# Moving the low-part weight splits (W1 chunks 2 and 3, the W1 remainder, W2) from VectorE and GpSimd to TensorE identity matmuls with ScalarE evacuation

A Trainium2 kernel in raw Bass, reviewed for correctness before it was run.

## The reference

~~~python
import numpy as np
import jax
import jax.numpy as jnp
def _softmax(x, axis=-1):
    return jax.nn.softmax(x, axis=axis)
def _gelu(x):
    return jax.nn.gelu(x, approximate=True)
def _silu(x):
    return jax.nn.silu(x)
def _sigmoid(x):
    return jax.nn.sigmoid(x)
def _layernorm(x, axis=-1, eps=1e-05):
    m = jnp.mean(x, axis=axis, keepdims=True)
    v = jnp.var(x, axis=axis, keepdims=True)
    return (x - m) / jnp.sqrt(v + eps)
def _scatter_add(tgt, idx, src, axis=0):
    return tgt.at[idx].add(src)
def _segment_sum(src, seg, n):
    return jax.ops.segment_sum(src, seg, n)
kernel_name = 'mk_gnn_preln_d1_gnn_r8_10062d'
def setup_inputs(seed: int=0):
    np.random.seed(seed)
    _w = jnp.asarray
    def _rec_inputs():
        import jax
        import jax.numpy as jnp
        _gk = jax.random.key(seed)
        x = -0.0003713 + 1 * jax.random.normal(jax.random.fold_in(_gk, 1), (6250, 256), jnp.float32)
        _s = jax.random.randint(jax.random.fold_in(_gk, 2), (50000,), 0, 6250, jnp.int32)
        _d = jax.random.randint(jax.random.fold_in(_gk, 3), (50000,), 0, 6250, jnp.int32)
        _loop = jnp.arange(6250, dtype=jnp.int32)
        src = jnp.concatenate([_s, _d, _loop])
        dst = jnp.concatenate([_d, _s, _loop])
        _o = jnp.argsort(dst, stable=True)
        src = src[_o]
        dst = dst[_o]
        edge_attr_96 = -4.21973e-05 + 0.999841 * jax.random.normal(jax.random.fold_in(_gk, 12), (106250, 96), jnp.float32)
        return (x, src, dst, edge_attr_96)
    x, src, dst, edge_attr_96 = _rec_inputs()
    def _L0_gnn_setup():
        import jax, jax.numpy as jnp
        import numpy as np
        N_NODES = 6250
        N_EDGES = 100000
        EDGE_F = 96
        NODE_F = 256
        GLOB_F = 64
        HIDDEN = 1024
        N_GRAPHS = 8
        MLP_IN = NODE_F + 3 * EDGE_F + GLOB_F
        key = jax.random.key(seed)
        ks = jax.random.split(key, 9)
        x = jax.random.normal(ks[0], (N_NODES, NODE_F), dtype=jnp.float32)
        edge_attr = jax.random.normal(ks[1], (N_EDGES, EDGE_F), dtype=jnp.float32)
        u = jax.random.normal(ks[2], (N_GRAPHS, GLOB_F), dtype=jnp.float32)
        W1 = jax.random.normal(ks[3], (MLP_IN, HIDDEN), dtype=jnp.float32) * (1.0 / np.sqrt(MLP_IN))
        b1 = jax.random.normal(ks[4], (HIDDEN,), dtype=jnp.float32) * 0.01
        W2 = jax.random.normal(ks[5], (HIDDEN, NODE_F), dtype=jnp.float32) * (1.0 / np.sqrt(HIDDEN))
        b2 = jax.random.normal(ks[6], (NODE_F,), dtype=jnp.float32) * 0.01
        edge_index = jax.random.randint(ks[7], (2, N_EDGES), 0, N_NODES, dtype=jnp.int64 if jax.config.jax_enable_x64 else jnp.int32)
        batch = jnp.sort(jax.random.randint(ks[8], (N_NODES,), 0, N_GRAPHS, dtype=jnp.int32))
        return {'x': x, 'edge_attr': edge_attr, 'u': u, 'W1': W1, 'b1': b1, 'W2': W2, 'b2': b2, 'edge_index': edge_index, 'batch': batch}
    _L0_gnn_all = _L0_gnn_setup()
    _L0_gnn_in = {k: v for k, v in _L0_gnn_all.items() if k in ('u', 'W1', 'b1', 'W2', 'b2')}
    del _L0_gnn_all
    return {'x': x, 'src': src, 'dst': dst, 'edge_attr_96': edge_attr_96, 'L0_gnn_u': _L0_gnn_in['u'], 'L0_gnn_W1': _L0_gnn_in['W1'], 'L0_gnn_b1': _L0_gnn_in['b1'], 'L0_gnn_W2': _L0_gnn_in['W2'], 'L0_gnn_b2': _L0_gnn_in['b2']}
def reference(x, src, dst, edge_attr_96, L0_gnn_u, L0_gnn_W1, L0_gnn_b1, L0_gnn_W2, L0_gnn_b2):
    import jax
    import jax.numpy as jnp
    def _L0_gnn_ref(x, edge_attr, u, W1, b1, W2, b2, edge_index, batch):
        import jax, jax.numpy as jnp
        import numpy as np
        N_NODES = 6250
        N_EDGES = 100000
        EDGE_F = 96
        NODE_F = 256
        GLOB_F = 64
        HIDDEN = 1024
        N_GRAPHS = 8
        MLP_IN = NODE_F + 3 * EDGE_F + GLOB_F
        col = edge_index[1]
        n = x.shape[0]
        out1 = jax.ops.segment_sum(edge_attr, col, num_segments=n)
        cnt = jax.ops.segment_sum(jnp.ones((edge_attr.shape[0], 1), edge_attr.dtype), col, num_segments=n)
        out2 = jax.ops.segment_max(edge_attr, col, num_segments=n)
        out2 = jnp.where(cnt > 0, out2, jnp.zeros_like(out2))
        out3 = out1 / jnp.maximum(cnt, 1.0)
        h = jnp.concatenate([x, out1, out2, out3, u[batch]], axis=1)
        h = jax.nn.relu(h @ W1 + b1) @ W2 + b2
        return h + x
    edge_index = jnp.stack([src, dst])
    batch0 = jnp.zeros((6250,), jnp.int32)
    h = jnp.maximum(_layernorm(x, axis=-1), 0.0)
    x = x + _L0_gnn_ref(h, edge_attr_96, L0_gnn_u, L0_gnn_W1, L0_gnn_b1, L0_gnn_W2, L0_gnn_b2, edge_index, batch0)
    return x
_drawn_inputs = setup_inputs
def setup_inputs(seed=0):
    import zlib
    import numpy as np
    out = dict(_drawn_inputs(seed))
    spreads = {}
    factors = {'L0_gnn_b1': 8.0, 'L0_gnn_b2': 8.0}
    for name, (base, spread) in spreads.items():
        noise = np.random.default_rng([zlib.crc32(name.encode()), seed]).standard_normal(out[name].shape)
        drawn = base * np.exp(spread * noise) if base else spread * noise
        out[name] = jnp.asarray(drawn.astype(out[name].dtype))
    for name, factor in factors.items():
        out[name] = (out[name] * factor).astype(out[name].dtype)
    return out
~~~

## The kernel before

This version passed the check below.

Parts that the change does not touch are left out, as marked.

~~~python
import itertools
import concourse.bass as bass
from concourse import mybir
P = 128
def gnn_block(nc, x, dst, edge, u, W1, b1, W2, b2, out):
    f32, f32r, i32, bf16 = mybir.dt.float32, mybir.dt.float32r, mybir.dt.int32, mybir.dt.bfloat16
    ALU, ACT, AX = mybir.AluOpType, mybir.ActivationFunctionType, mybir.AxisListType
    N, D = x.shape
    NE, F = edge.shape
    G = u.shape[1]
    H = W1.shape[1]
    HC = H // P
    K = D + 3 * F
    assert K + G == W1.shape[0]
    KC = K // P
    KR = K - KC * P
    CAT = KC * P + 3 * KR
    FMAX = 3.3895e38
    EPS = 1e-5
    PER = -(-N // P)
    TWICE = PER * P - N
    LOW = [2, 2, 5, 5, 8, 8, 9, 9, 10, 10, 10, 10, 10, 10, 11, 11, 12, 12, 12, 12, 13, 13, 13, 13, 14, 14, 14, 14, 15, 15, 15, 15,
           15, 15, 15, 15, 16, 16, 16, 16, 17, 17, 17, 17, 18, 18, 18, 18, 20]
    CAP = [15, 15, 15, 15, 16, 16, 17, 17, 17, 17, 17, 17, 18, 18, 19, 19, 19, 19, 19, 19, 20, 20, 20, 20, 21, 21, 21, 21, 22, 22,
           22, 22, 23, 23, 24, 24, 24, 24, 25, 25, 27, 27, 28, 28, 29, 31, 32, 35, 40]
    assert len(LOW) == len(CAP) == PER
    BATCHES = [[(4, 5)], [(6, 7)], [(8, 9), (44,)], [(10, 11), (45,)], [(12, 13), (46,)], [(14, 15), (47,)], [(16, 17), (48,)],
               [(18, 19), (42, 43)], [(20, 21), (40, 41)], [(22, 23), (38, 39)], [(24, 25), (36, 37)], [(26, 27), (34, 35)],
               [(28, 29), (32, 33)], [(0, 1), (2, 3)], [(30, 31)]]
    NB = len(BATCHES)
    NCH = NB * HC
# ... lines 32 to 43 left out
    assert sorted(tiles) == list(range(PER)) and len(tiles) == PER
    NG = len(groups)
    assert all(len(gs) <= 2 for gs in BATCHES)
    ELL, ES = 56, 26
    assert all(n * (k1 + k2) <= ELL and n * k2 <= ES for _, n, k1, k2, _, _ in groups)
    MASKED = 4
    assert all(k2 <= k1 or a < MASKED for a, _, k1, k2, _, _ in groups)
    KM = max(k2 for _, _, _, k2, _, _ in groups)
    XS = 4
    WARM = 46
    def width(b):
        return len(t_of[b])
    def before_in_slot(b, k):
        older = [c for c in range(b) if width(c) > k]
        return t_of[older[-1]][k] if older else None
    SC = 850
    SR = NE // SC
    STEP = 50
    SPR = SC // STEP
    NS = NE // STEP
    assert SR * SC == NE and SR <= P and SPR * STEP == SC and NS * STEP == NE
    WIN = 21 * STEP
    MEAN = NE // N
# ... lines 67 to 70 left out
    ON_ACT = list(range(1, 45, 2))
    ON_DVE = [q for q in range(PER + 1) if q not in ON_ACT]
    ROW = 250
    NROW = NE // ROW
    assert NROW * ROW == NE
    def sbuf(name, shape, dt=f32):
        return nc.alloc_sbuf_tensor(name, shape, dt)
# ... lines 78 to 91 left out
    SLOT = (ELL + ES) * F
# ... lines 93 to 113 left out
    assert first_edges + 2 * H <= ELL * F
    raw1 = [t.rearrange("p (c h) -> p c h", h=H) for t in (ell[1][:, 0:2 * H], ell[0][:, first_edges:first_edges + 2 * H])]
    raw1r = hff[:, 0:H]
    raw2 = xrf[:, 2 * 4 * D:4 * 4 * D].rearrange("p (c d) -> p c d", d=D)
    assert HC * D == 2 * 4 * D and H == 2 * 4 * P
    w1u = es[1][0:G, 0:H]
    u0, b1c = sbuf("u0", [G, 1]), sbuf("b1c", [P, HC])
    junkd, junka = ([catf[:, a + 304 * i:a + 304 * (i + 1)] for i in range(2)] for a in (1216, 1824))
    warm = sbuf("warm", [P, 2])
    pid, lim, basep = sbuf("pid", [P, 1]), sbuf("lim", [P, 1]), sbuf("basep", [P, 1])
    brow = catf[0:SR, 1088:1088 + P]
    tail = sbuf("tail", [WIN // STEP, STEP], i32)
    thr, thrh = sbuf("thr", [P, PER + 1]), sbuf("thrh", [P, PER + 1])
    lorow, wcrow, lohalf = sbuf("lorow", [P, PER + 1]), sbuf("wcrow", [P, PER + 1]), sbuf("lohalf", [P, PER + 1])
    lowrow, caprow, trow = sbuf("lowrow", [P, PER]), sbuf("caprow", [P, PER]), sbuf("trow", [P, PER])
    iotak = sbuf("iotak", [P, KM])
    ones_b, ones_f = sbuf("ones_b", [SR, 1], bf16), sbuf("ones_f", [P, 1])
    rowf, rowi, wstart = sbuf("rowf", [P, 1]), sbuf("rowi", [P, 1], i32), sbuf("wstart", [P, 1])
    cnt, eloc = sbuf("cnt", [P, PER + 1]), sbuf("eloc", [P, PER + 1])
# ... lines 133 to 141 left out
    def psum(name, shape):
        return nc.alloc_psum_tensor(name, shape, f32)
    l1ps = [psum(f"l1ps{i}", [P, 4 * P]) for i in range(2)]
    yps = [psum(f"yps{i}", [P, 2 * D]) for i in range(4)]
    tps, tpr = psum("tps", [P, 4 * P]), psum("tpr", [P, 4 * P])
    S = nc.alloc_semaphore
    consts, seam_free = S("consts"), S("seam_free")
    sd_in, seam_in, dstp_in, w1a_in, w1b_in, w1r_in, w2_in, c_in, win_in = (S(n) for n in
        ("sd_in", "seam_in", "dstp_in", "w1a_in", "w1b_in", "w1r_in", "w2_in", "c_in", "win_in"))
    coarse, counted, row_ready = S("coarse"), S("counted"), S("row_ready")
    thr_ready, act_counts, dve_counts = S("thr_ready"), S("act_counts"), S("dve_counts")
    w_hi, w_lo, w_pool, bias_ps, bias_set = S("w_hi"), S("w_lo"), S("w_pool"), S("bias_ps"), S("bias_set")
    e_step, warm_up = S("e_step"), S("warm_up")
    idx_ready, mask_ready, bad_ready, bad_ps, bad_step, flag_ready = (S(n) for n in
        ("idx_ready", "mask_ready", "bad_ready", "bad_ps", "bad_step", "flag_ready"))
    dve_step, dve_turn, mb_step, t1_step = S("dve_step"), S("dve_turn"), S("mb_step"), S("t1_step")
    x_in = [S(f"x_in{i}") for i in range(XS)]
    stored = [S(f"stored{i}") for i in range(XS)]
    ell_in = [S(f"ell_in{i}") for i in range(2)]
    masked, tree_done = S("masked"), S("tree_done")
    var_ready, std_ready, ln_done = S("var_ready"), S("std_ready"), S("ln_done")
    h_done, outs_done, over_done, trans_done = S("h_done"), S("outs_done"), S("over_done"), S("trans_done")
# ... lines 164 to 168 left out
    dstp = nc.dram_tensor("dstp", [NS + WIN // STEP, STEP], i32, kind="Internal").ap()
    gsum = nc.dram_tensor("gsum", [N, F], f32, kind="Internal").ap()
    gmax = nc.dram_tensor("gmax", [N, F], f32, kind="Internal").ap()
    gcnt = nc.dram_tensor("gcnt", [N, 1], f32, kind="Internal").ap()
    dst_row = dst.rearrange("(r c) -> r c", c=ROW)
    dst_sd = dst.rearrange("(r c) -> r c", c=SC)
    XUSES = [[b for b in range(NB) if b % XS == i] for i in range(XS)]
    def xs_count(b):
        return 16 * sum(width(c) for c in range(b + 1) if c % XS == b % XS)
    def ell_count(g):
        return 32 * sum(groups[c][1] for c in range(g + 1) if c % 2 == g % 2)
    def evac_count(b, bank=1):
        return sum((width(c) + 1) // 2 for c in range(b)) + min(bank + 1, (width(b) + 1) // 2)
    def ybank(b, j):
        return yps[b % 2 * 2 + j // 2]
    def ks(j):
        return slice(j * P, (j + 1) * P)
    EARLY = 8
    assert max(BATCHES[0][0] + BATCHES[1][0]) < EARLY and min(BATCHES[0][0] + BATCHES[1][0]) >= MASKED
    assert width(0) == width(1) == 2 and len(groups) > 2 and g_of[1] == [1]
    def trans_at(b, k):
        return HC - 1 if b == 1 else (3, 4, 6, 7)[k]
    def trans_bank(b, k):
        return yps[2 + b] if b < 2 and k == 1 else tps
    with nc.Block() as block:
        @block.sync
        def _(sp):
# ... lines 196 to 198 left out
            sp.dma_start(dstp[NS:NS + WIN // STEP, :], tail[:, :]).then_inc(dstp_in, 16)
            sp.dma_start(sd[0:SR - 1, SC:SC + 1], dst_sd[1:SR, 0:1], allow_slow_non_contiguous=True).then_inc(seam_in, 16)
            sp.wait_ge(win_in, 16)
            for c in range(0, KC, 2):
                sp.dma_start(raw1[c // 2], W1[c * P:(c + 2) * P, :].rearrange("(c p) h -> p c h", p=P)).then_inc((w1a_in, w1b_in)[c // 2], 16)
            for r in range(3):
                sp.dma_start(raw1r[r * KR:(r + 1) * KR, :], W1[KC * P:K, :]).then_inc(w1r_in, 16)
            sp.dma_start(raw2, W2.rearrange("(c p) d -> p c d", p=P)).then_inc(w2_in, 16)
            sp.dma_start(w1u, W1[K:K + G, :]).then_inc(c_in, 16)
            sp.dma_start(u0[:, :], u[0:1, :].rearrange("a g -> g a"), allow_slow_non_contiguous=True).then_inc(c_in, 16)
            sp.dma_start(b1c[:, :], b1.rearrange("(c p) -> p c", p=P), allow_slow_non_contiguous=True).then_inc(c_in, 16)
            sp.dma_start(b2b[:, :], b2.rearrange("(a d) -> a d", a=1).broadcast_to([P, D])).then_inc(c_in, 16)
            sp.wait_ge(flag_ready, 1)
            general = sp.value_load(flag[0:1, 0:1], min_val=0, max_val=1)
            with sp.If(general > 0):
                for p, gout in enumerate((gsum, gmax)):
                    with sp.Fori(0, NROW) as r:
                        sp.wait_ge(g_used, r + (p * NROW + 1))
                        sp.dma_start(gdst, dst_row[bass.ds(r, 1), :]).then_inc(g_in, 16)
                        sp.dma_start(eT[0:F, :], edge[bass.ds(r * ROW, ROW), :].rearrange("e f -> f e"), allow_slow_non_contiguous=True).then_inc(g_in, 16)
                    sp.wait_ge(g_done, p + 1)
                    sp.dma_start(gout.rearrange("n f -> f n"), nodeT[0:F, :], allow_slow_non_contiguous=True).then_inc(g_out, 16)
                    if p == 0:
                        sp.dma_start(gcnt.rearrange("n a -> a n"), nodeT[F:F + 1, :], allow_slow_non_contiguous=True).then_inc(g_out, 16)
                    sp.wait_ge(g_out, 32 + p * 16)
        @block.gpsimd
        def _(pool):
# ... lines 226 to 232 left out
            pool.iota(thr[:, :], pattern=[[1, PER + 1]], base=0, channel_multiplier=PER, **kw)
            pool.iota(wiota[:, :], pattern=[[1, P]], base=0, channel_multiplier=0, **kw).then_inc(consts, 1)
            for a, z in ((0, 9), (9, 25), (25, PER + 1)):
                w = part(z - 1)[1]
# ... lines 237 to 244 left out
            pool.memset(ones_f[:, :], 1.0)
            pool.memset(bad[:, :], 0.0).then_inc(consts, 1)
            pool.wait_ge(row_ready, 1)
            pool.wait_ge(dstp_in, 32)
            pool.indirect_dma_start(out=dw[:, :], out_offset=None, in_=dstp,
                                    in_offset=bass.IndirectOffsetOnAxis(ap=rowi[:, 0:1], axis=0)).then_inc(win_in, 16)
            pool.wait_ge(w1a_in, 16)
            pool.tensor_copy(w1h[:, 0:2, :], raw1[0]).then_inc(w_pool, 1)
            pool.wait_ge(w_pool, 1)
            pool.tensor_tensor(out=w1l[:, 0:2, :], in0=raw1[0], in1=w1h[:, 0:2, :], op=ALU.subtract).then_inc(w_pool, 1)
            def gather_x(b, ks_):
                if b >= XS and ks_[0] == 0:
# ... lines 257 to 271 left out
                gather_edges(g, idx1, 0, k1)
                gather_edges(g, idx2, k1, k2)
            def scatter(b):
                for k, t in enumerate(t_of[b]):
                    i = tiles[t]
                    pool.wait_ge(evac_done, evac_count(b, k // 2))
                    pool.indirect_dma_start(out=out, out_offset=bass.IndirectOffsetOnAxis(ap=oidx[:, i:i + 1], axis=0),
                                            in_=xr[:, b % XS, k, :], in_offset=None,
                                            bounds_check=N - 1, oob_is_err=False).then_inc(stored[b % XS], 16)
            pool.wait_ge(w_hi, 1)
            pool.wait_ge(w_pool, 2)
            pool.tensor_tensor(out=w1r[KR:2 * KR, :], in0=raw1r[KR:2 * KR, :], in1=w1r[KR:2 * KR, :], op=ALU.subtract).then_inc(w_pool, 1)
            pool.wait_ge(w_pool, 3)
            pool.wait_ge(idx_ready, 1)
            gather_x(0, [0])
            pool.wait_ge(idx_ready, 2)
            gather_edges(0, idx1, 0, groups[0][2])
            pool.wait_ge(idx_ready, 3)
            gather_edges(0, idx2, groups[0][2], groups[0][3])
            gather_x(0, list(range(1, width(0))))
            pool.wait_ge(w_hi, 3)
            pool.tensor_tensor(out=w2l[:, :, :], in0=raw2, in1=w2h[:, :, :], op=ALU.subtract).then_inc(w_pool, 1)
            pool.wait_ge(flag_ready, 1)
            general = pool.value_load(flag[0:1, 0:1], min_val=0, max_val=1)
            def gather_general(g):
                a, n, _, _, _, _ = groups[g]
                with pool.If(general > 0):
                    pool.wait_ge(g_out, 48)
                    pool.wait_ge(gt_used, g)
                    for j in range(n):
                        for lo, size, rows in ((0, F, gsum), (F, F, gmax), (2 * F, 1, gcnt)):
                            pool.indirect_dma_start(out=gst[:, j, lo:lo + size], out_offset=None, in_=rows,
                                                    in_offset=bass.IndirectOffsetOnAxis(ap=nid[:, a + j:a + j + 1], axis=0)).then_inc(gt_in, 16)
            gather_general(0)
            pool.wait_ge(w_pool, 2)
            gather_group(1)
            for s in range(-1, NB + 1):
                if s + 2 < NB:
                    if s == 0:
                        pool.wait_ge(w_pool, 4)
                    gather_x(s + 2, list(range(width(s + 2))))
                for i, g in enumerate(g_of[s + 1] if s + 1 < NB else []):
                    if g + 1 < NG:
                        gather_general(g + 1)
                    if g == 0:
                        pool.wait_ge(idx_ready, 6)
                        pool.wait_ge(w_lo, 1)
                    if g + 2 < NG:
                        gather_group(g + 2)
                    if i == 0 and s >= 1:
                        scatter(s - 1)
                if s + 1 >= NB:
                    scatter(s - 1)
            for i in range(XS):
                pool.wait_ge(stored[i], xs_count(XUSES[i][-1]))
        @block.scalar
        def _(act):
            act.wait_ge(consts, 2)
            act.activation(warm[:, 0:1], pid[:, :], ACT.Sign)
            act.wait_ge(thr_ready, 1)
            act.wait_ge(win_in, 16)
            for i, q in enumerate(ON_ACT):
                lo, w = part(q)
                act.wait_ge(act_counts, max(i - 1, 0))
                act.activation(junka[i % 2][:, 0:w], dw[:, lo:lo + w], ACT.Sign, bias=thrh[:, q:q + 1], scale=-1.0,
                               accum_out=cnt[:, q:q + 1]).then_inc(act_counts, 1)
            act.wait_ge(w1r_in, 48)
            act.activation(w1r[:, :], raw1r[0:3 * KR, :], ACT.Copy).then_inc(w_hi, 1)
            act.wait_ge(w1b_in, 16)
            act.activation(w1h[:, 2:4, :], raw1[1], ACT.Copy).then_inc(w_hi, 1)
            act.wait_ge(w2_in, 16)
            act.activation(w2h[:, :, :], raw2, ACT.Copy).then_inc(w_hi, 1)
            act.activation(warm[:, 1:2], pid[:, :], ACT.Sqrt)
            def root(b):
                n = width(b)
                act.wait_ge(var_ready, b + 1)
                act.activation(sd_[:, b % 2, 0:n], ve[:, b % 2, 0:n], ACT.Sqrt).then_inc(std_ready, 1)
            def mask(g, piece=0, pieces=1):
                a, n, k1, k2, _, _ = groups[g]
                if g == 1 and piece == 0:
                    act.wait_ge(bias_ps, 1)
                if g <= 2:
                    act.wait_ge(mask_ready, g)
                if piece == 0:
                    act.wait_ge(ell_in[g % 2], ell_count(g))
# ... lines 357 to 362 left out
            def relu(C):
# ... lines 364 to 368 left out
                act.wait_ge(l2_done, max(C - 2, 0))
                act.activation(hh[C % 3][:, 0:cols], l1ps[C % 2][:, 0:cols], ACT.Relu, bias=b1e[:, m:m + 1]).then_inc(hi_done, 1)
            def norm(b, k):
                old = before_in_slot(b, k)
# ... lines 373 to 376 left out
                if old is not None:
                    act.wait_ge(trans_done, old + 1)
                act.activation(cat[:, k, 0:D], xr[:, b % XS, k, :], ACT.Relu, bias=off[:, b % 2, k:k + 1], scale=rs[:, b % 2, k:k + 1]).then_inc(h_done, 1)
            def means(g):
                a, n, _, _, k, t = groups[g]
                act.wait_ge(tree_done, g + 1)
                for j in range(n):
                    c, sc = cat[:, k + j, :], rc[:, a + j:a + j + 1]
                    act.activation(c[:, D + 2 * F:KC * P], c[:, D:D + F - KR], ACT.Copy, scale=sc)
                    act.activation(c[:, KC * P:CAT].rearrange("p (r k) -> p r k", k=KR), c[:, None, D + F - KR:D + F].broadcast_to([P, 3, KR]),
                                   ACT.Copy, scale=sc).then_inc(outs_done, 1)
            def in_hi(b, k):
                act.wait_ge(trans_done, t_of[b][k] + 1)
                if k == 0 and b >= 2:
                    act.wait_ge(l1_done, (b - 1) * HC)
                act.activation(inh[b % 2][:, :, ks(k)], trans_bank(b, k)[:, :].rearrange("p (c n) -> p c n", n=P), ACT.Copy).then_inc(hiT_done, 1)
            def rem_in_hi(b):
                n = width(b)
                act.wait_ge(trans_done, t_of[b][-1] + 1)
                act.activation(inr[b % 2][:, 0:n * P], tpr[0:3 * KR, 0:n * P], ACT.Copy).then_inc(rem_hi, 1)
            def groups_in(b):
                return g_of[b] if b < NB else []
# ... lines 399 to 409 left out
            mask(1, 0, 2)
            act.wait_ge(bias_set, 1)
            relu(0)
            mask(1, 1, 2)
# ... lines 414 to 461 left out
                    if m == 7 and len(ahead) > 1:
                        mask(ahead[1], 0, 2)
        @block.tensor
        def _(pe):
            pe.wait_ge(consts, 1)
            pe.wait_ge(coarse, 1)
            for r in range(SPR):
                last = pe.matmul(l1ps[0][:, 0:1], gcmp[:, r, :], ones_b[:, :], start=(r == 0), stop=(r == SPR - 1))
            last.then_inc(counted, 1)
            pe.wait_ge(c_in, 64)
            for m in range(HC):
                last = pe.matmul(yps[0][:, m:m + 1], w1u[:, ks(m)], u0[:, :], start=True, stop=True)
            last.then_inc(bias_ps, 1)
            pe.wait_ge(bad_ready, 1)
            pe.matmul(yps[3][0:1, 0:2], ones_f[:, :], bad[:, :], start=True, stop=True).then_inc(bad_ps, 1)
            def transposes(b, k):
                t = t_of[b][k]
                g = next(g for g in g_of[b] if groups[g][5] <= t < groups[g][5] + groups[g][1])
                pe.wait_ge(over_done, g + 1)
                pe.wait_ge(h_done, t + 1)
                pe.wait_ge(outs_done, t + 1)
                if t >= 2 or trans_bank(b, k) is tps and t:
                    pe.wait_ge(loT_done, t if trans_bank(b, k) is tps else t_of[b][0])
                for c in range(KC):
                    pe.transpose(trans_bank(b, k)[:, ks(c)], cat[:, k, ks(c)], ident[:, :])
                if k == 0 and b:
                    pe.wait_ge(rem_lo, b)
                pe.transpose(tpr[0:3 * KR, ks(k)], cat[:, k, KC * P:CAT], ident[:, :]).then_inc(trans_done, 1)
            def layer1(C):
                b, m = C // HC, C % HC
                cols = width(b) * P
                if m == 0:
                    pe.wait_ge(hiT_done, t_of[b][-1] + 1)
                if C >= 2:
                    pe.wait_ge(hi_done, C - 1)
                ps = l1ps[C % 2][:, 0:cols]
                for wt in (w1h, w1l):
                    if C == 0 and wt is w1l:
                        pe.wait_ge(w_pool, 2)
                    for c in range(KC):
                        if C == 0 and wt is w1l and c == 2:
                            pe.wait_ge(w_lo, 1)
                        pe.matmul(ps, wt[:, c, ks(m)], inh[b % 2][:, c, 0:cols], start=(c == 0 and wt is w1h), stop=False)
                if m == 0:
                    pe.wait_ge(loT_done, t_of[b][-1] + 1)
                for c in range(KC):
                    pe.matmul(ps, w1h[:, c, ks(m)], inl[b % 2][:, c, 0:cols], start=False, stop=False)
                if m == 0:
                    pe.wait_ge(rem_lo, b + 1)
                if C == 0:
                    pe.wait_ge(w_pool, 3)
                pe.matmul(ps, w1r[:, ks(m)], inr[b % 2][:, 0:cols], start=False, stop=True).then_inc(l1_done, 1)
            def layer2(C):
                b, m = C // HC, C % HC
                n = width(b)
                if m == 0:
                    if b >= 2:
                        pe.wait_ge(evac_done, evac_count(b - 2))
                pe.wait_ge(hi_done, C + 1)
                for j in range(n):
# ... lines 522 to 524 left out
                pe.wait_ge(lo_done, C + 1)
                for j in range(n):
                    last = pe.matmul(ybank(b, j)[:, j % 2 * D:(j % 2 + 1) * D], hl[C % 3][:, ks(j)], w2h[:, m, :],
                                     start=False, stop=(m == HC - 1), skip_group_check=True)
                last.then_inc(l2_done, 1)
            pe.wait_ge(w_pool, 1)
            pe.wait_ge(warm_up, 1)
            for _ in range(WARM):
                pe.matmul(yps[3][:, 0:2 * P], w1h[:, 0, 0:P], w1h[:, 1, 0:2 * P], start=True, stop=True)
            transposes(0, 0)
            transposes(0, 1)
            for C in range(NCH):
                s, m = C // HC, C % HC
                if C == 0:
                    pe.wait_ge(w_hi, 2)
                if C == 2:
                    pe.wait_ge(w_hi, 3)
                    pe.wait_ge(w_pool, 4)
                if C and m == 0:
                    layer2(C - 2)
                layer1(C)
                if C >= 2 and m:
                    layer2(C - 2)
                for k in range(width(s + 1) if s + 1 < NB else 0):
                    if trans_at(s + 1, k) == m:
                        transposes(s + 1, k)
            for C in range(NCH - 2, NCH):
                layer2(C)
        @block.vector
        def _(dve):
            V = dve
# ... lines 556 to 558 left out
            dve.wait_ge(sd_in, 16)
            V.tensor_tensor(out=gcmp, in0=brow[:, None, :].broadcast_to([SR, SPR, P]),
                            in1=sd[0:SR, 0:SC].rearrange("p (r c) -> p r c", c=STEP)[:, :, 0:1].broadcast_to([SR, SPR, P]), op=ALU.is_gt).then_inc(coarse, 1)
            dve.wait_ge(consts, 2)
            V.tensor_scalar(out=lim[:, :], in0=pid[:, :], scalar1=float(P - 1), scalar2=float(TWICE), op0=ALU.is_equal, op1=ALU.mult).then_inc(dve_step, 1)
            dve.wait_ge(dve_step, next(step))
            V.tensor_scalar(out=thr[:, :], in0=thr[:, :], scalar1=lim[:, 0:1], scalar2=None, op0=ALU.subtract).then_inc(dve_step, 1)
            dve.wait_ge(dve_step, next(step))
            V.tensor_scalar(out=thrh[:, :], in0=thr[:, :], scalar1=-0.5, scalar2=None, op0=ALU.add).then_inc(thr_ready, 1)
            V.tensor_scalar(out=ident[:, :], in0=wiota[:, :], scalar1=pid[:, 0:1], scalar2=None, op0=ALU.is_equal).then_inc(dve_step, 1)
            dve.wait_ge(dve_step, next(step))
            dve.wait_ge(counted, 1)
            V.tensor_scalar(out=rowi[:, :], in0=l1ps[0][:, 0:1], scalar1=-1.0, scalar2=0.0, op0=ALU.add, op1=ALU.max).then_inc(row_ready, 1)
            V.tensor_scalar(out=rowf[:, :], in0=l1ps[0][:, 0:1], scalar1=-1.0, scalar2=0.0, op0=ALU.add, op1=ALU.max).then_inc(dve_step, 1)
            dve.wait_ge(dve_step, next(step))
            V.tensor_scalar(out=wstart[:, :], in0=rowf[:, :], scalar1=float(STEP), scalar2=None, op0=ALU.mult)
            dve.wait_ge(consts, 3)
            V.tensor_scalar(out=lorow[:, :], in0=lorow[:, :], scalar1=0.0, scalar2=None, op0=ALU.max).then_inc(e_step, 1)
            V.tensor_tensor(out=t1[:, :], in0=lowrow[:, :], in1=caprow[:, :], op=ALU.subtract).then_inc(t1_step, 1)
            V.tensor_scalar(out=last1[:, :], in0=lowrow[:, :], scalar1=-1.0, scalar2=float(NE), op0=ALU.mult, op1=ALU.add)
            V.memset(badw[:, 1:4, :], 0.0)
            dve.wait_ge(t1_step, 1)
            dve.wait_ge(e_step, 1)
            V.scalar_tensor_tensor(out=lohalf[:, :], in0=wcrow[:, :], scalar=0.5, in1=lorow[:, :], op0=ALU.mult, op1=ALU.add).then_inc(e_step, 1)
            V.tensor_scalar(out=last2[:, :], in0=t1[:, :], scalar1=float(NE), scalar2=None, op0=ALU.add)
            dve.wait_ge(seam_in, 16)
# ... lines 585 to 588 left out
            for i, q in enumerate(ON_DVE):
                lo, w = part(q)
                dve.wait_ge(dve_counts, max(i - 1, 0))
                V.tensor_scalar(out=junkd[i % 2][:, 0:w], in0=dw[:, lo:lo + w], scalar1=thr[:, q:q + 1], scalar2=0.0, op0=ALU.is_lt, op1=ALU.add,
                                accum_out=cnt[:, q:q + 1]).then_inc(dve_counts, 1)
            dve.wait_ge(dve_counts, len(ON_DVE))
            dve.wait_ge(act_counts, len(ON_ACT))
            odd = slice(ON_ACT[0], ON_ACT[-1] + 1, 2)
            dve.wait_ge(e_step, 2)
            V.tensor_tensor(out=eloc[:, :], in0=cnt[:, :], in1=lorow[:, :], op=ALU.add).then_inc(e_step, 1)
            dve.wait_ge(e_step, 3)
            V.scalar_tensor_tensor(out=eloc[:, odd], in0=cnt[:, odd], scalar=0.5, in1=lohalf[:, odd], op0=ALU.mult, op1=ALU.add).then_inc(dve_step, 1)
            dve.wait_ge(dve_step, next(step))
            V.tensor_tensor(out=dg[:, :], in0=eloc[:, 1:PER + 1], in1=eloc[:, 0:PER], op=ALU.subtract).then_inc(dve_step, 1)
            V.scalar_tensor_tensor(out=key[:, :], in0=eloc[:, 0:PER], scalar=64.0, in1=trow[:, :], op0=ALU.mult, op1=ALU.add)
            dve.wait_ge(dve_step, next(step))
            V.tensor_scalar(out=dg[:, :], in0=dg[:, :], scalar1=0.0, scalar2=127.0, op0=ALU.max, op1=ALU.min).then_inc(dve_step, 1)
            dve.wait_ge(dve_step, next(step))
            V.scalar_tensor_tensor(out=key[:, :], in0=dg[:, :], scalar=-2048.0 * 64.0, in1=key[:, :], op0=ALU.mult, op1=ALU.add).then_inc(dve_step, 1)
            V.tensor_scalar(out=basep[:, :], in0=thr[:, 0:1], scalar1=0.0, scalar2=None, op0=ALU.add)
            dve.wait_ge(dve_step, next(step))
# ... lines 610 to 615 left out
            def indices(i):
# ... lines 617 to 623 left out
                V.tensor_scalar(out=ba[:, i], in0=bi_[:, i], scalar1=wstart[:, 0:1], scalar2=None, op0=ALU.add)
                V.tensor_scalar(out=dg[:, i], in0=di_[:, i], scalar1=-1.0, scalar2=127.0, op0=ALU.mult, op1=ALU.add).then_inc(dve_step, 1)
                dve.wait_ge(dve_step, next(step))
                V.tensor_tensor(out=ef[:, i], in0=ba[:, i], in1=dg[:, i], op=ALU.add).then_inc(dve_step, 1)
# ... lines 628 to 635 left out
                dve.wait_ge(dve_step, next(step))
            def overlap(i):
                w = i.stop - i.start
                return V.tensor_tensor(out=mk[:, i, :], in0=iotak[:, None, :].broadcast_to([P, w, KM]), in1=t1[:, i, None].broadcast_to([P, w, KM]), op=ALU.is_ge)
            early, late = slice(0, EARLY), slice(EARLY, PER)
            order(0)
            indices(early)
            V.tensor_tensor(out=t1[:, early], in0=t1[:, early], in1=s2[:, early], op=ALU.subtract).then_inc(dve_step, 1)
            dve.wait_ge(dve_step, next(step))
            overlap(slice(MASKED, EARLY)).then_inc(mask_ready, 1)
            for r in range(1, 7):
                without(r - 1)
                order(r)
            indices(late)
            V.tensor_tensor(out=t1[:, late], in0=t1[:, late], in1=s2[:, late], op=ALU.subtract).then_inc(dve_step, 1)
            V.tensor_tensor(out=ef[:, :], in0=ef[:, :], in1=s2[:, :], op=ALU.subtract)
            V.tensor_scalar(out=rc[:, :], in0=dg[:, :], scalar1=1.0, scalar2=None, op0=ALU.max)
# ... lines 653 to 658 left out
            dve.wait_ge(bad_step, 1)
            V.tensor_reduce(out=bad[:, 0:1], in_=badw[:, :, :].rearrange("p a q -> p (a q)"), axis=AX.X, op=ALU.max).then_inc(bad_ready, 1)
            V.reciprocal(rc[:, :], rc[:, :])
            overlap(slice(0, MASKED)).then_inc(mb_step, 1)
            V.tensor_tensor(out=mb[:, :, :], in0=iotak[:, None, :].broadcast_to([P, MASKED, KM]), in1=ef[:, 0:MASKED, None].broadcast_to([P, MASKED, KM]), op=ALU.is_lt).then_inc(mb_step, 1)
            dve.wait_ge(bad_ps, 1)
            V.tensor_copy(bad[0:1, :], yps[3][0:1, 0:2]).then_inc(dve_step, 1)
            dve.wait_ge(dve_step, next(step))
            V.tensor_tensor(out=bad[0:1, 0:1], in0=bad[0:1, 0:1], in1=bad[0:1, 1:2], op=ALU.add).then_inc(dve_step, 1)
            dve.wait_ge(dve_step, next(step))
            V.tensor_scalar(out=flag[:, :], in0=bad[0:1, 0:1], scalar1=0.5, scalar2=None, op0=ALU.is_gt).then_inc(flag_ready, 1)
            dve.wait_ge(flag_ready, 1)
            general = dve.value_load(flag[0:1, 0:1], min_val=0, max_val=1)
# ... lines 672 to 774 left out
            def scales(b):
# ... lines 776 to 778 left out
                dve.wait_ge(dve_step, next(step))
                V.tensor_tensor(out=r2[:, p, 0:n], in0=r0[:, p, 0:n], in1=r0[:, p, 0:n], op=ALU.mult).then_inc(dve_step, 1)
                dve.wait_ge(dve_step, next(step))
                V.tensor_tensor(out=r2[:, p, 0:n], in0=r2[:, p, 0:n], in1=ve[:, p, 0:n], op=ALU.mult).then_inc(dve_step, 1)
                dve.wait_ge(dve_step, next(step))
                V.tensor_scalar(out=r2[:, p, 0:n], in0=r2[:, p, 0:n], scalar1=-0.5, scalar2=1.5, op0=ALU.mult, op1=ALU.add).then_inc(dve_step, 1)
                dve.wait_ge(dve_step, next(step))
                V.tensor_tensor(out=rs[:, p, 0:n], in0=r0[:, p, 0:n], in1=r2[:, p, 0:n], op=ALU.mult).then_inc(dve_step, 1)
                dve.wait_ge(dve_step, next(step))
                V.scalar_tensor_tensor(out=off[:, p, 0:n], in0=mv[:, p, 0:n, 0], scalar=-1.0, in1=rs[:, p, 0:n], op0=ALU.mult, op1=ALU.mult).then_inc(ln_done, 1)
            def lo(C):
                cols = width(C // HC) * P
                dve.wait_ge(hi_done, C + 1)
                if C >= 3:
                    dve.wait_ge(l2_done, C - 2)
                V.tensor_tensor(out=hl[C % 3][:, 0:cols], in0=hf[C % 2][:, 0:cols], in1=hh[C % 3][:, 0:cols], op=ALU.subtract).then_inc(lo_done, 1)
            def in_lo(b, k):
                dve.wait_ge(hiT_done, t_of[b][k] + 1)
                V.tensor_tensor(out=inl[b % 2][:, :, ks(k)], in0=trans_bank(b, k)[:, :].rearrange("p (c n) -> p c n", n=P), in1=inh[b % 2][:, :, ks(k)], op=ALU.subtract).then_inc(loT_done, 1)
            def rem_in_lo(b):
                n = width(b)
                dve.wait_ge(rem_hi, b + 1)
                V.tensor_tensor(out=inr[b % 2][2 * KR:3 * KR, 0:n * P], in0=tpr[2 * KR:3 * KR, 0:n * P], in1=inr[b % 2][2 * KR:3 * KR, 0:n * P], op=ALU.subtract).then_inc(rem_lo, 1)
            def residual(b):
                n = width(b)
# ... lines 804 to 813 left out
            def output(b):
                n = width(b)
                dve.wait_ge(l2_done, (b + 1) * HC)
                dve.wait_ge(xb_done, b + 1)
                for j in range(0, n, 2):
# ... lines 819 to 823 left out
                    in_lo(b, k)
                    if k == width(b) - 1:
                        rem_in_lo(b)
            tree_head(0)
            V.sem_inc(warm_up, 1)
            moments(0)
            tree_mid(0)
            scales(0)
            tree_tail(0)
            dve.wait_ge(w_hi, 2)
            V.tensor_tensor(out=w1l[:, 2:4, :], in0=raw1[1], in1=w1h[:, 2:4, :], op=ALU.subtract).then_inc(w_lo, 1)
            in_low(0, 0)
            in_low(0, 1)
            dve.wait_ge(mb_step, 2)
            V.tensor_tensor(out=mk[:, 0:MASKED, :], in0=mk[:, 0:MASKED, :], in1=mb[:, :, :], op=ALU.mult).then_inc(mb_step, 1)
            dve.wait_ge(bias_ps, 1)
            V.tensor_tensor(out=b1e[:, :], in0=yps[0][:, 0:HC], in1=b1c[:, :], op=ALU.add).then_inc(bias_set, 1)
            overlap(late).then_inc(mask_ready, 1)
            moments(1)
            lo(0)
            tree_head(1)
            lo(1)
            tree_mid(1)
            lo(2)
            residual(0)
            scales(1)
            lo(3)
            tree_tail(1)
            lo(4)
            V.tensor_scalar(out=oidx[:, :], in0=ti_[:, :], scalar1=lim[:, 0:1], scalar2=8192.0, op0=ALU.is_lt, op1=ALU.mult).then_inc(dve_step, 1)
            dve.wait_ge(mb_step, 3)
            V.tensor_scalar(out=mb[:, :, :], in0=mk[:, 0:MASKED, :], scalar1=2.0, scalar2=-1.0, op0=ALU.mult, op1=ALU.add).then_inc(mb_step, 1)
            dve.wait_ge(dve_step, next(step))
            V.tensor_tensor(out=oidx[:, :], in0=oidx[:, :], in1=nid[:, :], op=ALU.add)
            dve.wait_ge(mb_step, 4)
            V.tensor_scalar(out=mb[:, :, :], in0=mb[:, :, :], scalar1=FMAX, scalar2=None, op0=ALU.mult)
            lo(5)
# ... lines 861 to 902 left out
_INS = ["x", "dst", "edge_attr_96", "L0_gnn_u", "L0_gnn_W1", "L0_gnn_b1", "L0_gnn_W2", "L0_gnn_b2"]
def kernel(**inputs):
# ... lines 905 to 910 left out
    for name in _INS:
        a = _np.ascontiguousarray(inputs[name])
        arrays[f"in_{name}"] = a
        args.append(nc.dram_tensor(f"in_{name}", a.shape, _mybir.dt.from_np(a.dtype), kind="ExternalInput").ap())
    shape = inputs["x"].shape
    args.append(nc.dram_tensor("out_y", shape, _mybir.dt.float32, kind="ExternalOutput").ap())
# ... lines 917 to 920 left out
~~~

## The change

The low halves `w1l[:, 2:4]`, `w1r[KR:2*KR]` and `w2l` are now formed as `ident @ raw + negid @ high` in PSUM. ScalarE copies them out, so VectorE and GpSimd no longer spend setup time on the subtractions. Ten bank-sized pieces rotate through four PSUM banks that are idle before the main loop, paced by `low_ps` and `low_out`. The bias and bad-flag matmuls are placed around them, the warm-up is lengthened, and VectorE's early bias and mask work moves ahead of the first `in_low`.

~~~diff
--- before.py
+++ after.py
@@ -49,9 +49,9 @@
     MASKED = 4
     assert all(k2 <= k1 or a < MASKED for a, _, k1, k2, _, _ in groups)
     KM = max(k2 for _, _, _, k2, _, _ in groups)
     XS = 4
-    WARM = 46
+    WARM = 52
     def width(b):
         return len(t_of[b])
     def before_in_slot(b, k):
         older = [c for c in range(b) if width(c) > k]
@@ -119,8 +119,9 @@
     w1u = es[1][0:G, 0:H]
     u0, b1c = sbuf("u0", [G, 1]), sbuf("b1c", [P, HC])
     junkd, junka = ([catf[:, a + 304 * i:a + 304 * (i + 1)] for i in range(2)] for a in (1216, 1824))
     warm = sbuf("warm", [P, 2])
+    negid = sbuf("negid", [P, P], f32r)
     pid, lim, basep = sbuf("pid", [P, 1]), sbuf("lim", [P, 1]), sbuf("basep", [P, 1])
     brow = catf[0:SR, 1088:1088 + P]
     tail = sbuf("tail", [WIN // STEP, STEP], i32)
     thr, thrh = sbuf("thr", [P, PER + 1]), sbuf("thrh", [P, PER + 1])
@@ -149,10 +150,10 @@
     sd_in, seam_in, dstp_in, w1a_in, w1b_in, w1r_in, w2_in, c_in, win_in = (S(n) for n in
         ("sd_in", "seam_in", "dstp_in", "w1a_in", "w1b_in", "w1r_in", "w2_in", "c_in", "win_in"))
     coarse, counted, row_ready = S("coarse"), S("counted"), S("row_ready")
     thr_ready, act_counts, dve_counts = S("thr_ready"), S("act_counts"), S("dve_counts")
-    w_hi, w_lo, w_pool, bias_ps, bias_set = S("w_hi"), S("w_lo"), S("w_pool"), S("bias_ps"), S("bias_set")
-    e_step, warm_up = S("e_step"), S("warm_up")
+    w_hi, w_pool, bias_ps, bias_set = S("w_hi"), S("w_pool"), S("bias_ps"), S("bias_set")
+    e_step, warm_up, ident_ready, low_ps, low_out = (S(n) for n in ("e_step", "warm_up", "ident_ready", "low_ps", "low_out"))
     idx_ready, mask_ready, bad_ready, bad_ps, bad_step, flag_ready = (S(n) for n in
         ("idx_ready", "mask_ready", "bad_ready", "bad_ps", "bad_step", "flag_ready"))
     dve_step, dve_turn, mb_step, t1_step = S("dve_step"), S("dve_turn"), S("mb_step"), S("t1_step")
     x_in = [S(f"x_in{i}") for i in range(XS)]
@@ -182,8 +183,14 @@
     def ybank(b, j):
         return yps[b % 2 * 2 + j // 2]
     def ks(j):
         return slice(j * P, (j + 1) * P)
+    LOWS = [(raw1[1][:, c, a:a + 4 * P], w1h[:, 2 + c, a:a + 4 * P], w1l[:, 2 + c, a:a + 4 * P], slice(0, P), 1) for c in range(2) for a in (0, 4 * P)]
+    LOWS += [(raw1r[0:3 * KR, a:a + 4 * P], w1r[:, a:a + 4 * P], w1r[KR:2 * KR, a:a + 4 * P], slice(KR, 2 * KR), 2) for a in (0, 4 * P)]
+    LOWS += [(raw2[:, c:c + 2, :], w2h[:, c:c + 2, :], w2l[:, c:c + 2, :], slice(0, P), 3) for c in range(0, HC, 2)]
+    W1_LOWS = 4
+    def low_bank(i):
+        return (l1ps[0], l1ps[1], yps[1], yps[2])[i % 4]
     EARLY = 8
     assert max(BATCHES[0][0] + BATCHES[1][0]) < EARLY and min(BATCHES[0][0] + BATCHES[1][0]) >= MASKED
     assert width(0) == width(1) == 2 and len(groups) > 2 and g_of[1] == [1]
     def trans_at(b, k):
@@ -277,21 +284,15 @@
                     pool.wait_ge(evac_done, evac_count(b, k // 2))
                     pool.indirect_dma_start(out=out, out_offset=bass.IndirectOffsetOnAxis(ap=oidx[:, i:i + 1], axis=0),
                                             in_=xr[:, b % XS, k, :], in_offset=None,
                                             bounds_check=N - 1, oob_is_err=False).then_inc(stored[b % XS], 16)
-            pool.wait_ge(w_hi, 1)
-            pool.wait_ge(w_pool, 2)
-            pool.tensor_tensor(out=w1r[KR:2 * KR, :], in0=raw1r[KR:2 * KR, :], in1=w1r[KR:2 * KR, :], op=ALU.subtract).then_inc(w_pool, 1)
-            pool.wait_ge(w_pool, 3)
             pool.wait_ge(idx_ready, 1)
             gather_x(0, [0])
             pool.wait_ge(idx_ready, 2)
             gather_edges(0, idx1, 0, groups[0][2])
             pool.wait_ge(idx_ready, 3)
             gather_edges(0, idx2, groups[0][2], groups[0][3])
             gather_x(0, list(range(1, width(0))))
-            pool.wait_ge(w_hi, 3)
-            pool.tensor_tensor(out=w2l[:, :, :], in0=raw2, in1=w2h[:, :, :], op=ALU.subtract).then_inc(w_pool, 1)
             pool.wait_ge(flag_ready, 1)
             general = pool.value_load(flag[0:1, 0:1], min_val=0, max_val=1)
             def gather_general(g):
                 a, n, _, _, _, _ = groups[g]
@@ -307,16 +308,16 @@
             gather_group(1)
             for s in range(-1, NB + 1):
                 if s + 2 < NB:
                     if s == 0:
-                        pool.wait_ge(w_pool, 4)
+                        pool.wait_ge(low_ps, len(LOWS))
                     gather_x(s + 2, list(range(width(s + 2))))
                 for i, g in enumerate(g_of[s + 1] if s + 1 < NB else []):
                     if g + 1 < NG:
                         gather_general(g + 1)
                     if g == 0:
                         pool.wait_ge(idx_ready, 6)
-                        pool.wait_ge(w_lo, 1)
+                        pool.wait_ge(low_ps, W1_LOWS)
                     if g + 2 < NG:
                         gather_group(g + 2)
                     if i == 0 and s >= 1:
                         scatter(s - 1)
@@ -327,22 +328,28 @@
         @block.scalar
         def _(act):
             act.wait_ge(consts, 2)
             act.activation(warm[:, 0:1], pid[:, :], ACT.Sign)
+            act.wait_ge(ident_ready, 1)
+            act.activation(negid[:, :], ident[:, :], ACT.Copy, scale=-1.0).then_inc(ident_ready, 1)
             act.wait_ge(thr_ready, 1)
             act.wait_ge(win_in, 16)
             for i, q in enumerate(ON_ACT):
                 lo, w = part(q)
                 act.wait_ge(act_counts, max(i - 1, 0))
                 act.activation(junka[i % 2][:, 0:w], dw[:, lo:lo + w], ACT.Sign, bias=thrh[:, q:q + 1], scale=-1.0,
                                accum_out=cnt[:, q:q + 1]).then_inc(act_counts, 1)
+            act.wait_ge(w1b_in, 16)
+            act.activation(w1h[:, 2:4, :], raw1[1], ACT.Copy).then_inc(w_hi, 1)
             act.wait_ge(w1r_in, 48)
             act.activation(w1r[:, :], raw1r[0:3 * KR, :], ACT.Copy).then_inc(w_hi, 1)
-            act.wait_ge(w1b_in, 16)
-            act.activation(w1h[:, 2:4, :], raw1[1], ACT.Copy).then_inc(w_hi, 1)
             act.wait_ge(w2_in, 16)
             act.activation(w2h[:, :, :], raw2, ACT.Copy).then_inc(w_hi, 1)
             act.activation(warm[:, 1:2], pid[:, :], ACT.Sqrt)
+            for i, (_, _, low, rows, _) in enumerate(LOWS):
+                act.wait_ge(low_ps, i + 1)
+                ps = low_bank(i)[rows, :]
+                act.activation(low, ps if len(low.shape) == 2 else ps.rearrange("p (c d) -> p c d", d=D), ACT.Copy).then_inc(low_out, 1)
             def root(b):
                 n = width(b)
                 act.wait_ge(var_ready, b + 1)
                 act.activation(sd_[:, b % 2, 0:n], ve[:, b % 2, 0:n], ACT.Sqrt).then_inc(std_ready, 1)
@@ -467,14 +474,27 @@
             pe.wait_ge(coarse, 1)
             for r in range(SPR):
                 last = pe.matmul(l1ps[0][:, 0:1], gcmp[:, r, :], ones_b[:, :], start=(r == 0), stop=(r == SPR - 1))
             last.then_inc(counted, 1)
+            pe.wait_ge(ident_ready, 2)
+            def lows(i):
+                raw, high, _, rows, ready = LOWS[i]
+                n = raw.shape[0]
+                pe.wait_ge(w_hi, ready)
+                if i >= 4:
+                    pe.wait_ge(low_out, i - 3)
+                pe.matmul(low_bank(i)[0:n, :], ident[0:n, 0:n], raw, start=True, stop=False)
+                pe.matmul(low_bank(i)[0:n, :], negid[0:n, 0:n], high, start=False, stop=True).then_inc(low_ps, 1)
+            for i in range(W1_LOWS + 2):
+                lows(i)
+            pe.wait_ge(bad_ready, 1)
+            pe.matmul(yps[3][0:1, 0:2], ones_f[:, :], bad[:, :], start=True, stop=True).then_inc(bad_ps, 1)
+            for i in range(W1_LOWS + 2, len(LOWS)):
+                lows(i)
             pe.wait_ge(c_in, 64)
             for m in range(HC):
                 last = pe.matmul(yps[0][:, m:m + 1], w1u[:, ks(m)], u0[:, :], start=True, stop=True)
             last.then_inc(bias_ps, 1)
-            pe.wait_ge(bad_ready, 1)
-            pe.matmul(yps[3][0:1, 0:2], ones_f[:, :], bad[:, :], start=True, stop=True).then_inc(bad_ps, 1)
             def transposes(b, k):
                 t = t_of[b][k]
                 g = next(g for g in g_of[b] if groups[g][5] <= t < groups[g][5] + groups[g][1])
                 pe.wait_ge(over_done, g + 1)
@@ -498,19 +518,15 @@
                 for wt in (w1h, w1l):
                     if C == 0 and wt is w1l:
                         pe.wait_ge(w_pool, 2)
                     for c in range(KC):
-                        if C == 0 and wt is w1l and c == 2:
-                            pe.wait_ge(w_lo, 1)
                         pe.matmul(ps, wt[:, c, ks(m)], inh[b % 2][:, c, 0:cols], start=(c == 0 and wt is w1h), stop=False)
                 if m == 0:
                     pe.wait_ge(loT_done, t_of[b][-1] + 1)
                 for c in range(KC):
                     pe.matmul(ps, w1h[:, c, ks(m)], inl[b % 2][:, c, 0:cols], start=False, stop=False)
                 if m == 0:
                     pe.wait_ge(rem_lo, b + 1)
-                if C == 0:
-                    pe.wait_ge(w_pool, 3)
                 pe.matmul(ps, w1r[:, ks(m)], inr[b % 2][:, 0:cols], start=False, stop=True).then_inc(l1_done, 1)
             def layer2(C):
                 b, m = C // HC, C % HC
                 n = width(b)
@@ -530,17 +546,15 @@
             pe.wait_ge(w_pool, 1)
             pe.wait_ge(warm_up, 1)
             for _ in range(WARM):
                 pe.matmul(yps[3][:, 0:2 * P], w1h[:, 0, 0:P], w1h[:, 1, 0:2 * P], start=True, stop=True)
+            pe.wait_ge(low_out, len(LOWS))
             transposes(0, 0)
             transposes(0, 1)
             for C in range(NCH):
                 s, m = C // HC, C % HC
                 if C == 0:
                     pe.wait_ge(w_hi, 2)
-                if C == 2:
-                    pe.wait_ge(w_hi, 3)
-                    pe.wait_ge(w_pool, 4)
                 if C and m == 0:
                     layer2(C - 2)
                 layer1(C)
                 if C >= 2 and m:
@@ -564,10 +578,9 @@
             dve.wait_ge(dve_step, next(step))
             V.tensor_scalar(out=thr[:, :], in0=thr[:, :], scalar1=lim[:, 0:1], scalar2=None, op0=ALU.subtract).then_inc(dve_step, 1)
             dve.wait_ge(dve_step, next(step))
             V.tensor_scalar(out=thrh[:, :], in0=thr[:, :], scalar1=-0.5, scalar2=None, op0=ALU.add).then_inc(thr_ready, 1)
-            V.tensor_scalar(out=ident[:, :], in0=wiota[:, :], scalar1=pid[:, 0:1], scalar2=None, op0=ALU.is_equal).then_inc(dve_step, 1)
-            dve.wait_ge(dve_step, next(step))
+            V.tensor_scalar(out=ident[:, :], in0=wiota[:, :], scalar1=pid[:, 0:1], scalar2=None, op0=ALU.is_equal).then_inc(ident_ready, 1)
             dve.wait_ge(counted, 1)
             V.tensor_scalar(out=rowi[:, :], in0=l1ps[0][:, 0:1], scalar1=-1.0, scalar2=0.0, op0=ALU.add, op1=ALU.max).then_inc(row_ready, 1)
             V.tensor_scalar(out=rowf[:, :], in0=l1ps[0][:, 0:1], scalar1=-1.0, scalar2=0.0, op0=ALU.add, op1=ALU.max).then_inc(dve_step, 1)
             dve.wait_ge(dve_step, next(step))
@@ -829,17 +842,15 @@
             moments(0)
             tree_mid(0)
             scales(0)
             tree_tail(0)
-            dve.wait_ge(w_hi, 2)
-            V.tensor_tensor(out=w1l[:, 2:4, :], in0=raw1[1], in1=w1h[:, 2:4, :], op=ALU.subtract).then_inc(w_lo, 1)
+            dve.wait_ge(bias_ps, 1)
+            V.tensor_tensor(out=b1e[:, :], in0=yps[0][:, 0:HC], in1=b1c[:, :], op=ALU.add).then_inc(bias_set, 1)
+            dve.wait_ge(mb_step, 2)
+            V.tensor_tensor(out=mk[:, 0:MASKED, :], in0=mk[:, 0:MASKED, :], in1=mb[:, :, :], op=ALU.mult).then_inc(mb_step, 1)
+            overlap(late).then_inc(mask_ready, 1)
             in_low(0, 0)
             in_low(0, 1)
-            dve.wait_ge(mb_step, 2)
-            V.tensor_tensor(out=mk[:, 0:MASKED, :], in0=mk[:, 0:MASKED, :], in1=mb[:, :, :], op=ALU.mult).then_inc(mb_step, 1)
-            dve.wait_ge(bias_ps, 1)
-            V.tensor_tensor(out=b1e[:, :], in0=yps[0][:, 0:HC], in1=b1c[:, :], op=ALU.add).then_inc(bias_set, 1)
-            overlap(late).then_inc(mask_ready, 1)
             moments(1)
             lo(0)
             tree_head(1)
             lo(1)
~~~

## The check

The check is the build for the chip, then a run in the instruction-level simulator with its race detector on. The run must end, and the outputs must be finite and agree with the reference within bounds. The ways it can end:

A. it passes
B. a data race: two accesses to the same memory (SBUF, PSUM or DRAM) that nothing orders, a PSUM bank conflict among them
C. a semaphore race: a wait that different increments can meet, or an increment or clear that is not ordered with a wait and can change what the wait sees
D. deadlock or hang: instructions wait on each other for ever, whether the build finds the cycle, the simulator stops, or the run times out
E. NaN or inf turns up in an output or on the way
F. wrong values: finite, but they differ from the reference by more than the check allows
G. a read of memory that was never written or still holds another tile's data, or an access out of bounds
H. the build refuses the kernel: no space, an operand or instruction that the hardware rules do not allow, or a check of the builder such as low-precision accumulation
I. the chip stops the program with an error

## The review, before the run

Sizes: K = 256 + 288 = 544, KC = 4, KR = 32, HC = 8. `LOWS` has 4 + 2 + 4 = 10 entries. Each output is at most [128, 512] fp32, one bank.

**Bank rotation.** `low_bank` cycles l1ps[0], l1ps[1], yps[1], yps[2]. Piece i waits `low_out >= i - 3`, which is the evacuation of piece i-4. Later users come after `pe.wait_ge(low_out, len(LOWS))`: the transposes into tps and yps[2], `layer1` into l1ps, and `layer2`. yps[0] (bias) and yps[3] (bad flag, warm-up) are outside the rotation. Safe.

**First use of the banks.** l1ps[1], yps[1] and yps[2] have no earlier user. l1ps[0] does: the `counted` matmuls write column 0, and VectorE reads it twice, into `rowi` (`.then_inc(row_ready, 1)`) and then into `rowf` (`.then_inc(dve_step, 1)`).

`lows(0)` overwrites all of l1ps[0] after only `ident_ready >= 2` and `w_hi >= 1`.
- `ident_ready` comes from the `ident` write, before both reads, and from ScalarE's `negid`.
- `w_hi = 1` is ScalarE's `w1h[:, 2:4, :]` copy. Behind it are `thr_ready`, `win_in`, ScalarE's own `act_counts`, and `w1b_in`, whose DMA SP issues after `win_in`.
- `win_in` is the GpSimd window gather, which waits `row_ready` and `dstp_in`.

The chain therefore covers the `rowi` read and stops there. The `rowf` read is the next VectorE instruction. Its completion reaches only `dve_step` and later VectorE increments, and neither TensorE nor any visible engine on that chain waits on one of these before `lows(0)`.

Before the change, the next write to l1ps[0] was `layer1(0)`, far behind VectorE through `ln_done`, `h_done` and `hiT_done`. Now a TensorE write and a VectorE read of the same bank have no ordering edge. In time they are a DMA and 22 counting activations apart, but a happens-before detector does not credit time. The kernel even guards discarded junk buffers on a single engine with `act_counts`, which suggests a strict detector. SP's three omitted lines could close the hole only by waiting on VectorE after `rowf`; nothing shown suggests that. This place deserves the least trust.

**SBUF reuse.**
- raw1[1] in ell[0]: group 2's gather waits `low_ps >= 4`.
- raw2 in xr slots 2 and 3: `gather_x(2)` waits `low_ps >= 10`.
- raw1r in hf: ScalarE waits all of `low_ps` before `relu(0)`.
- ScalarE's own reads of the raws are covered through `w_hi`.
- w1u in es[1]: `mask(1)` still waits `bias_ps`.
- ell[1] still waits `w_pool >= 2`, and exactly two increments remain.

**w1r in place.** Pieces 4 and 5 use disjoint column halves. ScalarE writes rows 32:64 only after the matmul that read them. Safe.

**Semaphores.** `ident_ready` goes 1 (VectorE), then 2 (ScalarE, after waiting for 1). `low_ps`, `low_out` and `w_hi` each have one incrementing engine. The removed `dve_step` increment goes with its `next(step)` wait. The swapped `w_hi` order matches ready values 1, 2, 3.

**Deadlock.** TensorE blocks on `bad_ready` after piece 5. VectorE reaches that without any later TensorE result. ScalarE finishes `w2h` before evacuating, so `low_out` 1 and 2 arrive. Bias follows piece 9, and VectorE needs `bias_ps` only after `tree_tail(0)`. No cycle found.

**Numerics and operands.** Identity times raw, minus the already rounded high part, gives the same difference as before. Every PSUM row read was written. Two small build doubts remain: `raw2[:, c:c+2, :]` is a 3-D moving operand against a 2-D output, and `negid` adds 512 bytes per partition.

Chances: A 17%, B 66%, C 2%, D 3%, E 1%, F 2%, G 1%, H 7%, I 1%.

Forecast: B

## The result

The version failed with a data race.

~~~text
PsumBankConflict: PSUM bank conflict (core 0): PE WRITE(l1ps0) and the earlier DVE READ(l1ps0) both use PSUM bank 0, partitions 0-31, and nothing orders them: the earlier instruction is DVE instruction #7 and engine PE is only synchronized with DVE instructions through #6. Two engines may not access one 2048-byte PSUM bank within the same 32-partition quadrant at the same time, reads included and whether or not their bytes overlap (here partitions 0-127 on DVE and 0-127 on PE): the bank is one single-ported RAM per partition and the hardware does not arbitrate. On trn2 the NEFF runs to completion and NRT reports TRAINIUM_NC_ERROR_TYPE_PSUM_COLLISION (NRT_EXEC_COMPLETED_WITH_ERR, code 1004), a colliding read can return corrupted data and a colliding Activation or DVE write is mostly dropped; measured for every pairing of a PE write, an Activation read or write and a DVE read or write in one block, clean across quadrants and across banks. Order the two with a semaphore wait, or put them on different banks. (neuron-cc's scheduler fences such pairs, in a pass concourse does not run; Tile serializes the accesses to each PSUM bank.)
Prior Instruction I-6781 : DVE TensorScalarPtr out=[dt.float32@rowf_set:[[1, 128], [1, 1]]] in=[dt.float32@l1ps0_set:[[512, 128], [1, 1]], -1, 0] op0=AluOpType.add reverse0=False op1=AluOpType.max reverse1=False apply_transpose=False is_tensor_scalar_addr=False is_scalar_tensor_tensor=False is_tensor_tensor_scan=False negate_second_output=False  update:S[dve_step]++1
Current Instruction I-3058 :  PE Matmult wait:S[w_hi]>=1 out=[dt.float32@l1ps0_set:[[512, 128], [1, 512]]] in=[dt.float32@work_set+3072:[[15744, 128], [1, 512]], dt.float32@ident_set:[[128, 128], [1, 128]]] start_tensor_calc=True stop_tensor_calc=False tile_size=(128, 128) tile_position=(0, 0) 
~~~

## The repair

A later version passed the same check. Against the failing version:

~~~diff
--- before.py
+++ after.py
@@ -467,19 +467,19 @@
                     if 4 <= m < 7 and ahead:
                         mask(ahead[0], m - 4, 3)
                     if m == 7 and len(ahead) > 1:
                         mask(ahead[1], 0, 2)
         @block.tensor
         def _(pe):
             pe.wait_ge(consts, 1)
             pe.wait_ge(coarse, 1)
             for r in range(SPR):
-                last = pe.matmul(l1ps[0][:, 0:1], gcmp[:, r, :], ones_b[:, :], start=(r == 0), stop=(r == SPR - 1))
+                last = pe.matmul(tps[:, 0:1], gcmp[:, r, :], ones_b[:, :], start=(r == 0), stop=(r == SPR - 1))
             last.then_inc(counted, 1)
             pe.wait_ge(ident_ready, 2)
             def lows(i):
                 raw, high, _, rows, ready = LOWS[i]
                 n = raw.shape[0]
                 pe.wait_ge(w_hi, ready)
                 if i >= 4:
                     pe.wait_ge(low_out, i - 3)
                 pe.matmul(low_bank(i)[0:n, :], ident[0:n, 0:n], raw, start=True, stop=False)
@@ -575,20 +575,20 @@
                             in1=sd[0:SR, 0:SC].rearrange("p (r c) -> p r c", c=STEP)[:, :, 0:1].broadcast_to([SR, SPR, P]), op=ALU.is_gt).then_inc(coarse, 1)
             dve.wait_ge(consts, 2)
             V.tensor_scalar(out=lim[:, :], in0=pid[:, :], scalar1=float(P - 1), scalar2=float(TWICE), op0=ALU.is_equal, op1=ALU.mult).then_inc(dve_step, 1)
             dve.wait_ge(dve_step, next(step))
             V.tensor_scalar(out=thr[:, :], in0=thr[:, :], scalar1=lim[:, 0:1], scalar2=None, op0=ALU.subtract).then_inc(dve_step, 1)
             dve.wait_ge(dve_step, next(step))
             V.tensor_scalar(out=thrh[:, :], in0=thr[:, :], scalar1=-0.5, scalar2=None, op0=ALU.add).then_inc(thr_ready, 1)
             V.tensor_scalar(out=ident[:, :], in0=wiota[:, :], scalar1=pid[:, 0:1], scalar2=None, op0=ALU.is_equal).then_inc(ident_ready, 1)
             dve.wait_ge(counted, 1)
-            V.tensor_scalar(out=rowi[:, :], in0=l1ps[0][:, 0:1], scalar1=-1.0, scalar2=0.0, op0=ALU.add, op1=ALU.max).then_inc(row_ready, 1)
-            V.tensor_scalar(out=rowf[:, :], in0=l1ps[0][:, 0:1], scalar1=-1.0, scalar2=0.0, op0=ALU.add, op1=ALU.max).then_inc(dve_step, 1)
+            V.tensor_scalar(out=rowi[:, :], in0=tps[:, 0:1], scalar1=-1.0, scalar2=0.0, op0=ALU.add, op1=ALU.max).then_inc(row_ready, 1)
+            V.tensor_scalar(out=rowf[:, :], in0=tps[:, 0:1], scalar1=-1.0, scalar2=0.0, op0=ALU.add, op1=ALU.max).then_inc(dve_step, 1)
             dve.wait_ge(dve_step, next(step))
             V.tensor_scalar(out=wstart[:, :], in0=rowf[:, :], scalar1=float(STEP), scalar2=None, op0=ALU.mult)
             dve.wait_ge(consts, 3)
             V.tensor_scalar(out=lorow[:, :], in0=lorow[:, :], scalar1=0.0, scalar2=None, op0=ALU.max).then_inc(e_step, 1)
             V.tensor_tensor(out=t1[:, :], in0=lowrow[:, :], in1=caprow[:, :], op=ALU.subtract).then_inc(t1_step, 1)
             V.tensor_scalar(out=last1[:, :], in0=lowrow[:, :], scalar1=-1.0, scalar2=float(NE), op0=ALU.mult, op1=ALU.add)
             V.memset(badw[:, 1:4, :], 0.0)
             dve.wait_ge(t1_step, 1)
             dve.wait_ge(e_step, 1)
~~~

## Which parts matter

Each of these was run through the same check:

- only the part of the repair at lines 476 to 476 (from `last = pe.matmul(l1ps[0][:, 0:1], gcmp[:, r, :], ones_b[:, :], start=(`) of the failing version: read memory that it had not written, or went out of bounds ("RuntimeError: Attempt to read data for psum tensor l1ps0 (id: 1) accessed memory that's uninitialized")
- only the part of the repair at lines 584 to 585 (from `V.tensor_scalar(out=rowi[:, :], in0=l1ps[0][:, 0:1], scalar1=-1.0, sca`) of the failing version: read memory that it had not written, or went out of bounds ("RuntimeError: Attempt to read data for psum tensor tps (id: 7) accessed memory that's uninitialized")

## Why

**The fault.** `lows(0)` writes `l1ps[0]` while a VectorE read of that bank is not ordered before it. The `counted` matmuls leave the row count in column 0 of `l1ps[0]`, and VectorE reads it twice in a row. The first read makes `rowi` and ends in `.then_inc(row_ready, 1)`. The second makes `rowf` and ends in `.then_inc(dve_step, 1)`.

**What TensorE has waited for.** Before its first matmul, `lows(0)` passes `pe.wait_ge(ident_ready, 2)` and `pe.wait_ge(w_hi, ready)` with `ready` equal to 1.

- `ident_ready` reaches back to the `ident` write, which stands before both reads.
- `w_hi` at 1 is ScalarE's `w1h[:, 2:4, :]` copy. That copy stands behind `act.wait_ge(win_in, 16)`. `win_in` is raised by GpSimd's window gather, which stands behind `pool.wait_ge(row_ready, 1)`.

So the chain arrives at the `rowi` read and goes no further. The `rowf` read is the next VectorE instruction, and its `dve_step` increment is waited on by VectorE itself.

**The message.** The prior instruction writes `rowf_set`, is numbered DVE #7, and updates `dve_step`. TensorE is synchronized through #6, which fits `rowi`, the instruction before it in the code. The current instruction waits `S[w_hi]>=1` and writes 512 columns of `l1ps0_set`. In `LOWS` only pieces 0 to 3 carry ready value 1, and of these `low_bank` gives `l1ps[0]` to piece 0 alone. It is therefore the first matmul of `lows(0)`. The footprints overlap in bytes as well, since the 512 columns include column 0.

**Why the earlier version passed.** There, the next TensorE write to `l1ps[0]` was `layer1(0)`, after `pe.wait_ge(bad_ready, 1)`. VectorE raises `bad_ready` after it has waited for the `rowf` increment on `dve_step`. The change placed six pieces ahead of that wait and gave the first of them this bank.

**The repair.** It moves the row count to `tps`, in the matmul line and in both VectorE reads. `tps` is not in `low_bank`. Its next TensorE writer is `transposes(0, 0)`, which in code order follows `pe.wait_ge(bad_ready, 1)` and so is ordered after the `rowf` read. `l1ps[0]` then has no user before `lows(0)`. This removes the conflict instead of hiding it.

All three changed lines belong to the cure. The matmul line alone left VectorE reading an `l1ps0` that nothing had written. The two read lines alone left it reading an unwritten `tps`. Both of these runs stopped on the uninitialized read, so they show that producer and consumers must move together; they are not separate tests of the race.

Keeping the bank and making TensorE wait on a VectorE increment raised at or after the `rowf` read should also order the pair (not run).

**Not settled.** No run shows whether the two accesses would ever meet in time.

## On a chip

The Trainium skill's PSUM page reports that a TensorE write and a VectorE read in one bank and quadrant at the same time raise `PSUM_COLLISION` and can hand the reader wrong data; here that would spoil `rowf`, then `wstart` and the edge indices. By the code, a window gather and 22 counting activations on ScalarE stand between the `rowi` read and `lows(0)`, so the two would probably seldom or never coincide, but no semaphore guarantees it. No chip run is shown.

## The review in hindsight

The review forecast B and named the exact pair. The deciding step was to follow the chain behind `w_hi` link by link and ask which of two adjacent VectorE reads it covers: "The chain therefore covers the `rowi` read and stops there." It then checked where the other increment goes: "Its completion reaches only `dve_step`". It also refused to count the long stretch of work in between as ordering, which is how the checker judged it.

One connection was left unmade. To explain why the old version was safe, the review went through `ln_done`, `h_done` and `hiT_done`. The nearer edge was `pe.wait_ge(bad_ready, 1)`, which formerly preceded every reuse of the bank and now stands after piece 5; the review mentions that wait only under deadlock. Its build doubts about the 3-D moving operand and the size of `negid` did not come true: the repaired version keeps both and passes.

## What to carry to other kernels

When new work borrows a PSUM bank early in a kernel, list every earlier access to that bank and trace the new writer's waits back to the last one on each other engine. If two adjacent instructions read the bank and signal different semaphores, a chain through the first semaphore does not cover the second read. Elapsed work between two accesses is not an ordering edge. If the cure is to change banks, move the producer and all its readers together.
